# A change to a kernel

A Trainium2 kernel in Tile for eight cores. Each change is traced through the code before it is run; then its result is given, and at the end why.

## The inputs

From the reference program:

~~~python
kernel_name = 'mk_seq_preln_d1_jaxref_r4_8f8f4c'
~~~

The reference program's inputs, by name, type and shape, before any split over the cores:

~~~text
L0_attn_x: bfloat16 [8, 512, 256]
L0_attn_Wqkv_w: bfloat16 [768, 256]
L0_attn_Wqkv_b: bfloat16 [768]
L0_attn_conv_w: bfloat16 [256, 256, 3]
L0_attn_conv_b: bfloat16 [256]
L0_attn_out_w: bfloat16 [256, 256]
L0_attn_out_b: bfloat16 [256]
L0_ffn_wq: bfloat16 [256, 256]
L0_ffn_wk: bfloat16 [256, 256]
L0_ffn_wv: bfloat16 [256, 256]
L0_ffn_wo: bfloat16 [256, 256]
L0_ffn_w_router: bfloat16 [256, 8]
L0_ffn_wg: bfloat16 [8, 256, 704]
L0_ffn_wu: bfloat16 [8, 256, 704]
L0_ffn_wd: bfloat16 [8, 704, 256]
L0_ffn_g1: bfloat16 [256]
L0_ffn_g2: bfloat16 [256]
~~~

## The kernel

This version passes the check below. Lines that stand in the diff are not repeated here, as marked.

~~~python
# ... lines 1 to 3 stand in the diff
BF = DT.bfloat16
F32 = DT.float32
ALU = mybir.AluOpType
ACTF = mybir.ActivationFunctionType
D, NH, HD, S, NE, HID = 256, 16, 16, 512, 8, 704
CAP = 112
LN_EPS, RMS_EPS = 1e-5, 1e-6
def input_shard_spec():
    return {"L0_attn_x": (("core_a", "core_b", "hbm"), None, None)}
def _rope_tables():
    inv = 1.0 / 10000.0 ** (np.arange(0, HD, 2, dtype=np.float32) / HD)
    f = np.einsum("i,j->ij", np.arange(S, dtype=np.float32), inv)
    emb = np.concatenate([f, f], -1)
    cos = np.tile(np.cos(emb).T, (8, 1))
    sin = np.tile(np.sin(emb).T, (8, 1))
    return cos.astype(np.float32), sin.astype(np.float32)
class Kern:
    def __init__(self, tc, ins, outs):
        self.tc, self.nc, self.ins, self.out = tc, tc.nc, ins, outs[0]
    def t(self, shape, dt, name):
        return self.cp.tile(shape, dt, name=name)
    def psum(self, shape, dt, name):
# ... lines 26 to 70 stand in the diff
            g = ins["L0_ffn_wg"][e].rearrange("(t p) h -> p t h", p=128)
            u = ins["L0_ffn_wu"][e].rearrange("(t p) h -> p t h", p=128)
            nc.sync.dma_start(out=w[:, :, 0:HID], in_=g)
# ... lines 74 to 114 stand in the diff
            for kc in range(2):
# ... lines 116 to 122 stand in the diff
            wv = w[:].rearrange("p t (h j) -> p (t h) j", j=HD)
            rv = r[:].rearrange("p t (h j) -> p (t h) j", j=HD)
# ... lines 125 to 130 stand in the diff
    def stats(self, src_blocks, name):
        nc = self.nc
        nb = len(src_blocks)
        mv = self.sp.tile([128, nb, 2], F32, name=name + "_mv")
        for i, s in enumerate(src_blocks):
            st = self.sp.tile([128, 6], F32, name=name + "_st")
# ... lines 137 to 143 stand in the diff
        for fc in range(2):
            for i, s in enumerate(srcs):
                nc.tensor.transpose(ps[:, fc, i * 128:(i + 1) * 128], s[:, fc * 128:(fc + 1) * 128], self.ident[:])
        if scale is None and bias is None:
            nc.vector.tensor_copy(dst, ps[:])
            return
        for fc in range(2):
            if scale is not None:
# ... lines 152 to 171 stand in the diff
            n = nq - u[0][1]
            w = 2 * n * len(u)
            for ft in range(2):
                for rp in range(2):
                    ps = self.pss.tile([128, 2, 512], F32, name="ps_s", tag="s")
                    for j, (kb, qlo) in enumerate(u):
                        for e in range(2):
                            for r in range(2):
                                rg = (rp * 2 + r) * 32
                                c = (j * 2 + e) * n
                                nc.tensor.matmul(
                                    ps[:, r, c:c + n],
                                    lhsT=kks[e][rg:rg + 32, ft, kb * 128:(kb + 1) * 128],
                                    rhs=qT[rg:rg + 32, ft, q0 + qlo:q0 + nq],
                                    start=True, stop=True)
                    p = self.pp.tile([128, 2, len(u), 2, n], BF, name="P", tag=f"P{w}")
                    nc.scalar.activation(
                        p[:].rearrange("p r j e n -> p r (j e n)"), ps[:, :, 0:w], ACTF.Exp, scale=0.25)
                    for j, (kb, qlo) in enumerate(u):
                        if kb * 128 >= q0 + qlo:
                            for r in range(2):
                                v = p[:, r, j, :, 0:128]
                                nc.gpsimd.affine_select(v, v, [[0, 2], [1, 128]], ALU.is_ge, 0.0, base=0, channel_multiplier=-1)
# ... lines 195 to 200 stand in the diff
                for kb in range(qb + 1):
                    p, r, j, e, qlo = P[(hd, kb)]
                    off = (qb - b0) * 128 - qlo
                    nc.tensor.matmul(pv[:, hd, :], lhsT=p[:, r, j, e, off:off + 128], rhs=va[:, kb, hd, :],
# ... lines 205 to 215 stand in the diff
        with ExitStack() as st:
            self.cp = st.enter_context(tc.tile_pool(name="const", bufs=1))
            self.sp = st.enter_context(tc.tile_pool(name="small", bufs=4))
            self.pss = st.enter_context(tc.tile_pool(name="pss", bufs=2, space=bass.MemoryType.PSUM))
            self.pm = st.enter_context(tc.tile_pool(name="pm", bufs=2, space=bass.MemoryType.PSUM))
            self.pu = st.enter_context(tc.tile_pool(name="pu", bufs=2, space=bass.MemoryType.PSUM))
            with tc.tile_pool(name="raw", bufs=1) as self.raw:
                self.load()
            with ExitStack() as s2:
                self.wp = s2.enter_context(tc.tile_pool(name="work", bufs=2, reuse_waits="tile"))
                self.pp = s2.enter_context(tc.tile_pool(name="P", bufs=8, reuse_waits="tile"))
                self.body()
            self.gp = st.enter_context(tc.tile_pool(name="gather", bufs=1, reuse_waits="tile"))
            self.gather()
    def body(self):
        nc = self.nc
        self.rec = self.t([128, 12, NH], F32, "rec")
        self.xT = self.t([128, 2, S], BF, "xT")
        self.qT = self.t([128, 2, S], BF, "qT")
        self.kE = self.t([128, 2, S], BF, "kE")
        self.kO = self.t([128, 2, S], BF, "kO")
        self.va = self.t([128, 4, NH, 17], BF, "va")
        nc.gpsimd.memset(self.va[:, :, :, 16:17], 1.0)
        self.cT = self.t([128, 2, S + 2], BF, "cT")
        nc.gpsimd.memset(self.cT[:, :, 0:1], 0.0)
        nc.gpsimd.memset(self.cT[:, :, S + 1:S + 2], 0.0)
        self.q2T = self.t([128, 2, S], BF, "q2T")
        self.c2T = self.t([128, 2, S], BF, "c2T")
        self.nT = self.t([128, 2, S], BF, "nT")
        self.q3T = self.t([128, 2, S], BF, "q3T")
        self.k3E = self.t([128, 2, S], BF, "k3E")
        self.k3O = self.t([128, 2, S], BF, "k3O")
# ... lines 248 to 283 stand in the diff
        tk = slice(h * 256, h * 256 + 256)
        mv = self.stats([self.x[:, b, :] for b in bs], "l1")
        ve = self.sp.tile([128, 2], F32, name="l1_ve")
        nc.vector.tensor_scalar(ve[:], mv[:, :, 1], LN_EPS, None, ALU.add)
        rs = self.sp.tile([128, 2], F32, name="l1_rs")
        self.rsq(rs[:], ve[:])
        xs = []
        for i, b in enumerate(bs):
# ... lines 292 to 329 stand in the diff
        t0 = h * 256
        for ft in range(2):
            n = 0
            for k in range(3):
                for kc in range(2):
                    nc.tensor.matmul(ps[:, ft, :], lhsT=self.wcT[:, k, kc, ft * 128:(ft + 1) * 128],
# ... lines 336 to 528 stand in the diff
        mine = self.y[:].rearrange("p b d -> p (b d)")
        with tc.collective(replica_groups=[list(range(8))], shared_outs=[every[:]], sems=1) as cc:
            (recv,) = cc.sems
            cc.remote_dma_broadcast_einops(every[:], mine, remote_sem=recv, repeat="R p f -> S p R f")
            cc.wait_inc(recv, 16, acquire=[every[:]])
        for r in range(8):
            (nc.sync if r % 2 else nc.scalar).dma_start(
                out=self.out[r].rearrange("(b p) d -> p b d", p=128),
                in_=every[:, r, :].rearrange("p (b d) -> p b d", d=D))
def kernel(tc, ins, outs):
    Kern(tc, ins, outs).run()
~~~

## The check

Each version is built for the chip and then run in the instruction-level simulator with its race detector on. The run must end, and the outputs must be finite and agree with the reference within bounds. A version can fail by a data race, a semaphore race, a deadlock, NaN or inf, wrong values, a read of memory that it has not written, or a refusal by the build. The simulator fills memory that was never written with NaN and refuses most reads of bytes that still belong to an earlier tile. Tile gives a tile its slot at its first write; tiles of one tag take their slots in the order in which the code first writes them, while other ready work may be reordered; a deadlock over slots is found when the kernel is built.

## Change 1, to the kernel above

~~~diff
--- before.py
+++ after.py
@@ -1,3 +1,4 @@
+import ml_dtypes
 import numpy as np
 from concourse import bass, mybir
 DT = mybir.dt
@@ -26,45 +27,50 @@
         return self.pm.tile(shape, dt, name=name, tag="mm")
     def load(self):
         nc, ins = self.nc, self.ins
+        bf = lambda a: np.asarray(a, np.float32).astype(ml_dtypes.bfloat16)
         x = ins["L0_attn_x"]
         self.x = self.t([128, 4, D], BF, "x")
-        engs = [nc.sync, nc.scalar]
-        for b in range(4):
-            engs[b % 2].dma_start(out=self.x[:, b, :], in_=x[0, b * 128:(b + 1) * 128, :])
-        self.ident = self.t([128, 128], BF, "ident")
-        import ml_dtypes
-        eye = np.eye(128, dtype=np.float32).astype(ml_dtypes.bfloat16)
-        nc.sync.dma_start(out=self.ident[:], in_=nc.inline_tensor(eye, "c_eye")[:, :])
         wqkv = self.raw.tile([128, 6, D], BF, name="wqkv")
         wq_src = ins["L0_attn_Wqkv_w"].rearrange("(t p) i -> p t i", p=128)
+        xs = x[0].rearrange("(b p) d -> p b d", p=128)
+        nc.sync.dma_start(out=self.x[:, 0:2, :], in_=xs[:, 0:2, :])
         nc.scalar.dma_start(out=wqkv[:, 0:4, :], in_=wq_src[:, 0:4, :])
-        nc.sync.dma_start(out=wqkv[:, 4:6, :], in_=wq_src[:, 4:6, :])
-        rows = self.raw.tile([12, 128], BF, name="rows")
-        nc.gpsimd.dma_start(out=rows[0:6, :], in_=ins["L0_attn_Wqkv_b"].rearrange("(t p) -> t p", p=128))
-        nc.gpsimd.dma_start(out=rows[6:8, :], in_=ins["L0_attn_conv_b"].rearrange("(t p) -> t p", p=128))
-        nc.gpsimd.dma_start(out=rows[8:10, :], in_=ins["L0_ffn_g1"].rearrange("(t p) -> t p", p=128))
-        nc.gpsimd.dma_start(out=rows[10:12, :], in_=ins["L0_ffn_g2"].rearrange("(t p) -> t p", p=128))
-        self.outb = self.t([1, D], BF, "outb")
-        nc.gpsimd.dma_start(out=self.outb[:], in_=ins["L0_attn_out_b"].rearrange("(o d) -> o d", o=1))
+        nc.sync.dma_start(out=self.x[:, 2:4, :], in_=xs[:, 2:4, :])
+        rows = self.raw.tile([6, 128], BF, name="rows")
+        nc.sync.dma_start(out=rows[:], in_=ins["L0_attn_Wqkv_b"].rearrange("(t p) -> t p", p=128))
+        nc.scalar.dma_start(out=wqkv[:, 4:6, :], in_=wq_src[:, 4:6, :])
+        self.neghalf = self.t([128, 4], F32, "neghalf")
+        nc.vector.memset(self.neghalf[:], -0.5)
+        warm = self.t([128, 1], F32, "warm")
+        nc.scalar.activation(warm[:], self.neghalf[:, 0:1], ACTF.Exp)
+        self.ones = self.t([128, 128], BF, "ones")
+        nc.vector.memset(self.ones[:], 1.0)
+        self.ident = self.t([128, 128], BF, "ident")
+        nc.gpsimd.affine_select(self.ident[:], self.ones[:], [[1, 128]], ALU.is_equal, 0.0, base=0, channel_multiplier=-1)
+        self.pmask = self.t([128, 2], F32, "pmask")
+        pm = (np.arange(128)[:, None] // 16 % 2 == np.array([[0, 1]])).astype(np.float32)
+        nc.gpsimd.dma_start(out=self.pmask[:], in_=nc.inline_tensor(pm, "c_pm")[:, :])
         convw = self.raw.tile([128, 2, D * 3], BF, name="convw")
         nc.sync.dma_start(out=convw[:], in_=ins["L0_attn_conv_w"].rearrange("(t p) i k -> p t (i k)", p=128))
+        rows2 = self.raw.tile([6, 128], BF, name="rows2")
+        for i, k in enumerate(("L0_attn_conv_b", "L0_ffn_g1", "L0_ffn_g2")):
+            nc.sync.dma_start(out=rows2[2 * i:2 * i + 2, :], in_=ins[k].rearrange("(t p) -> t p", p=128))
         outw = self.raw.tile([128, 2, D], BF, name="outw")
-        nc.scalar.dma_start(out=outw[:], in_=ins["L0_attn_out_w"].rearrange("(t p) i -> p t i", p=128))
+        nc.sync.dma_start(out=outw[:], in_=ins["L0_attn_out_w"].rearrange("(t p) i -> p t i", p=128))
         self.wff = {}
-        for i, k in enumerate(("wq", "wk", "wv", "wo")):
+        for k in ("wq", "wk", "wv", "wo"):
             w = self.t([128, 2, D], BF, "w_" + k)
-            engs[i % 2].dma_start(out=w[:], in_=ins["L0_ffn_" + k].rearrange("(t p) o -> p t o", p=128))
+            nc.sync.dma_start(out=w[:], in_=ins["L0_ffn_" + k].rearrange("(t p) o -> p t o", p=128))
             self.wff[k] = w
         cos, sin = _rope_tables()
         self.cos = self.t([128, S], BF, "cos")
         self.sin = self.t([128, S], BF, "sin")
-        nc.sync.dma_start(out=self.cos[:], in_=nc.inline_tensor(cos.astype(ml_dtypes.bfloat16), "c_cos")[:, :])
-        nc.sync.dma_start(out=self.sin[:], in_=nc.inline_tensor(sin.astype(ml_dtypes.bfloat16), "c_sin")[:, :])
+        nc.sync.dma_start(out=self.cos[:], in_=nc.inline_tensor(bf(cos), "c_cos")[:, :])
+        nc.sync.dma_start(out=self.sin[:], in_=nc.inline_tensor(bf(sin), "c_sin")[:, :])
+        self.outb = self.t([1, D], BF, "outb")
+        nc.sync.dma_start(out=self.outb[:], in_=ins["L0_attn_out_b"].rearrange("(o d) -> o d", o=1))
         self.wr = self.t([128, 2, NE], BF, "wr")
         nc.sync.dma_start(out=self.wr[:], in_=ins["L0_ffn_w_router"].rearrange("(t p) o -> p t o", p=128))
-        tri = np.triu(np.ones((128, 128), np.float32), 1).astype(ml_dtypes.bfloat16)
-        self.tri = self.t([128, 128], BF, "tri")
-        nc.sync.dma_start(out=self.tri[:], in_=nc.inline_tensor(tri, "c_tri")[:, :])
         self.wgu, self.wd = [], []
         for e in range(NE):
             w = self.t([128, 2, 2 * HID], BF, f"wgu{e}")
@@ -74,41 +80,41 @@
             nc.sync.dma_start(out=w[:, :, HID:HID + 64], in_=u[:, :, 640:HID])
             nc.sync.dma_start(out=w[:, :, HID + 64:2 * HID], in_=u[:, :, 0:640])
             wd = self.t([128, 6, D], BF, f"wd{e}")
-            nc.gpsimd.memset(wd[64:128, 5, :], 0.0)
             nc.sync.dma_start(out=wd[:, 0:5, :], in_=ins["L0_ffn_wd"][e][0:640].rearrange("(t p) o -> p t o", p=128))
             nc.sync.dma_start(out=wd[0:64, 5, :], in_=ins["L0_ffn_wd"][e][640:HID])
             self.wgu.append(w)
             self.wd.append(wd)
-        self.neghalf = self.t([128, 4], F32, "neghalf")
-        nc.gpsimd.memset(self.neghalf[:], -0.5)
-        self.ones = self.t([128, 128], BF, "ones")
-        nc.vector.memset(self.ones[:], 1.0)
-        pm = (np.arange(128)[:, None] // 16 % 2 == np.array([[0, 1]])).astype(np.float32)
-        self.pmask = self.t([128, 2], F32, "pmask")
-        nc.scalar.dma_start(out=self.pmask[:], in_=nc.inline_tensor(pm, "c_pm")[:, :])
+        self.wqkT = self.t([128, 4, 2, 128], BF, "wqkT")
+        for ts in ((0, 2), (1, 3)):
+            ps = self.psum([128, 2, 2, 128], BF, "ps_wqk")
+            for i, t in enumerate(ts):
+                for kc in range(2):
+                    nc.tensor.transpose(ps[:, i, kc, :], wqkv[:, t, kc * 128:(kc + 1) * 128], self.ident[:])
+            nc.scalar.copy(self.wqkT[:, ts[0]:ts[1] + 1:2], ps[:])
+        self.cols = self.t([128, 6], F32, "cols")
+        ps = self.psum([128, 6], BF, "ps_cols")
+        nc.tensor.transpose(ps[:], rows[:], self.ident[0:6, 0:6])
+        nc.scalar.copy(self.cols[:], ps[:])
+        self.wvT = self.t([128, 2, D], BF, "wvT")
+        ps = self.psum([128, 2, D], BF, "ps_wv")
+        for kc in range(2):
+            for t in range(2):
+                nc.tensor.transpose(ps[:, kc, t * 128:(t + 1) * 128], wqkv[:, 4 + t, kc * 128:(kc + 1) * 128], self.ident[:])
+        nc.scalar.copy(self.wvT[:], ps[:])
+        self.raws = (convw, outw, rows2)
+    def load2(self):
+        nc = self.nc
+        convw, outw, rows2 = self.raws
+        self.tri = self.t([128, 128], BF, "tri")
+        nc.gpsimd.affine_select(self.tri[:], self.ones[:], [[1, 128]], ALU.is_ge, 0.0, base=0, channel_multiplier=-1)
         self.iota_c = self.t([128, CAP], BF, "iota_c")
-        nc.gpsimd.iota(self.iota_c[:], [[1, CAP]], base=0, channel_multiplier=0, allow_small_or_imprecise_dtypes=True)
+        nc.gpsimd.iota(self.iota_c[:], [[1, CAP]], base=1, channel_multiplier=0, allow_small_or_imprecise_dtypes=True)
         self.iota_e = self.t([128, NE], F32, "iota_e")
         nc.gpsimd.iota(self.iota_e[:], [[1, NE]], base=0, channel_multiplier=0, allow_small_or_imprecise_dtypes=True)
-        self.cols = self.t([128, 12], F32, "cols")
-        ps = self.psum([128, 12], BF, "ps_cols")
-        nc.tensor.transpose(ps[:], rows[:], self.ident[0:12, 0:12])
-        nc.vector.tensor_copy(self.cols[:], ps[:])
-        self.wqkT = self.t([128, 2, 4, 128], BF, "wqkT")
-        ps = self.psum([128, 2, 4, 128], BF, "ps_wqk")
-        for kc in range(2):
-            for t in range(4):
-                nc.tensor.transpose(ps[:, kc, t, :], wqkv[:, t, kc * 128:(kc + 1) * 128], self.ident[:])
-        nc.scalar.copy(self.wqkT[:], ps[:])
-        self.wvT = self.t([128, 2, D], BF, "wvT")
-        self.woT = self.t([128, 2, D], BF, "woT")
-        ps = self.psum([128, 2, 2, D], BF, "ps_wvo")
-        for kc in range(2):
-            for t in range(2):
-                nc.tensor.transpose(ps[:, 0, kc, t * 128:(t + 1) * 128], wqkv[:, 4 + t, kc * 128:(kc + 1) * 128], self.ident[:])
-                nc.tensor.transpose(ps[:, 1, kc, t * 128:(t + 1) * 128], outw[:, t, kc * 128:(kc + 1) * 128], self.ident[:])
-        nc.scalar.copy(self.wvT[:], ps[:, 0])
-        nc.scalar.copy(self.woT[:], ps[:, 1])
+        self.cols2 = self.t([128, 6], F32, "cols2")
+        ps = self.psum([128, 6], BF, "ps_cols2")
+        nc.tensor.transpose(ps[:], rows2[:], self.ident[0:6, 0:6])
+        nc.vector.tensor_copy(self.cols2[:], ps[:])
         self.wcT = self.t([128, 3, 2, D], BF, "wcT")
         for k in range(3):
             ps = self.psum([128, 2, D], BF, "ps_wc")
@@ -116,7 +122,13 @@
                 for t in range(2):
                     src = convw[:, t, :].rearrange("p (i k) -> p i k", k=3)[:, kc * 128:(kc + 1) * 128, k]
                     nc.tensor.transpose(ps[:, kc, t * 128:(t + 1) * 128], src, self.ident[:])
-            nc.scalar.copy(self.wcT[:, k], ps[:])
+            nc.vector.tensor_copy(self.wcT[:, k], ps[:])
+        self.woT = self.t([128, 2, D], BF, "woT")
+        ps = self.psum([128, 2, D], BF, "ps_wo")
+        for kc in range(2):
+            for t in range(2):
+                nc.tensor.transpose(ps[:, kc, t * 128:(t + 1) * 128], outw[:, t, kc * 128:(kc + 1) * 128], self.ident[:])
+        nc.vector.tensor_copy(self.woT[:], ps[:])
         for k in ("wq", "wk"):
             w = self.wff[k]
             r = self.t([128, 2, D], BF, "r_" + k)
@@ -125,6 +137,10 @@
             nc.gpsimd.tensor_scalar(rv[:, :, 0:8], wv[:, :, 8:16], -1.0, None, ALU.mult)
             nc.gpsimd.tensor_copy(rv[:, :, 8:16], wv[:, :, 0:8])
             self.wff[k + "r"] = r
+        for e in range(NE):
+            nc.gpsimd.memset(self.wd[e][64:128, 5, :], 0.0)
+        for hb in self.hbuf:
+            nc.gpsimd.memset(hb[64:128, 5, :], 0.0)
     def rsq(self, dst, src):
         n = src.shape[1]
         self.nc.gpsimd.tensor_tensor(dst, src, self.neghalf[:, 0:n], ALU.pow)
@@ -137,7 +153,7 @@
             nc.vector.bn_stats(st[:], s)
             nc.vector.bn_aggr(mv[:, i, :], st[:])
         return mv
-    def to_feat(self, srcs, dst, h, scale=None, bias=None):
+    def to_feat(self, srcs, dst, scale=None, bias=None):
         nc = self.nc
         nb = len(srcs)
         ps = self.psum([128, 2, nb * 128], BF, "ps_tr")
@@ -152,20 +168,17 @@
                 nc.vector.tensor_scalar(dst[:, fc, :], ps[:, fc, :], scale[:, fc:fc + 1], None, ALU.mult)
             else:
                 nc.vector.tensor_scalar(dst[:, fc, :], ps[:, fc, :], bias[:, fc:fc + 1], None, ALU.add)
-    def attn(self, qT, kE, kO, va, blocks, idx, ctx_out):
+    def att_s(self, qT, kE, kO, blocks, idx):
         nc = self.nc
         b0, nb = blocks[0], len(blocks)
         nq = nb * 128
         q0 = b0 * 128
-        P = {}
+        P = self.P[idx, b0] = {}
         kks = (kE, kO)
-        units, kb = [], 0
         last = b0 + nb - 1
         if nb == 1:
             kbs = list(range(last + 1))
-            while kbs:
-                units.append([(k, 0) for k in kbs[:2]])
-                kbs = kbs[2:]
+            units = [[(k, 0) for k in kbs[i:i + 2]] for i in range(0, len(kbs), 2)]
         else:
             units = [[(k, max(0, (k - b0) * 128))] for k in range(last + 1)]
         for u in units:
@@ -195,6 +208,11 @@
                         for r in range(2):
                             for e in range(2):
                                 P[(ft * 8 + (rp * 2 + r) * 2 + e, kb)] = (p, r, j, e, qlo)
+    def att_pv(self, va, blocks, idx, dst, bias=None):
+        nc = self.nc
+        b0 = blocks[0]
+        P = self.P.pop((idx, b0))
+        ctxs = []
         for qb in blocks:
             pv = self.psum([128, NH, 17], F32, "ps_pv")
             for hd in range(NH):
@@ -205,11 +223,11 @@
                                      start=(kb == 0), stop=(kb == qb))
             rec = self.rec[:, idx * 4 + qb, :]
             nc.vector.reciprocal(rec, pv[:, :, 16])
-            ctx = ctx_out(qb)
+            ctx = self.wp.tile([128, D], BF, name="ctx")[:]
             nc.vector.tensor_tensor(ctx.rearrange("p (h d) -> p h d", d=HD), pv[:, :, 0:16],
                                     rec.unsqueeze(2).to_broadcast([128, NH, HD]), ALU.mult)
-    def ctx_tile(self, qb):
-        return self.wp.tile([128, D], BF, name="ctx")[:]
+            ctxs.append(ctx)
+        self.to_feat(ctxs, dst, bias=bias)
     def run(self):
         tc, nc = self.tc, self.nc
         from contextlib import ExitStack
@@ -248,36 +266,51 @@
         self.va3 = self.t([128, 4, NH, 17], BF, "va3")
         nc.gpsimd.memset(self.va3[:, :, :, 16:17], 1.0)
         self.c3T = self.t([128, 2, S], BF, "c3T")
-        self.n2T = self.t([128, 2, S], BF, "n2T")
         self.x1 = self.t([128, 4, D], F32, "x1")
         self.z = self.t([128, 4, D], F32, "z")
-        self.hh = self.z
-        self.rr = self.x1
-        self.n2 = self.t([128, 4, D], BF, "n2")
         self.y = self.t([128, 4, D], BF, "y")
         self.hbuf = [self.t([128, 6, CAP], BF, f"hbuf{i}") for i in range(2)]
-        for hb in self.hbuf:
-            nc.gpsimd.memset(hb[64:128, 5, :], 0.0)
+        self.P = {}
         G = ((0, 1), (2,), (3,))
-        for h in range(2):
-            self.ln1_qkv(h)
-        self.attn1(G[0])
-        self.attn1(G[1])
+        vb = self.cols[:, 4:6]
+        ts = lambda b: slice(b[0] * 128, b[-1] * 128 + 128)
+        ts1 = lambda b: slice(b[0] * 128 + 1, b[-1] * 128 + 129)
+        def s1(g): self.att_s(self.qT, self.kE, self.kO, G[g], 0)
+        def s2(g): self.att_s(self.q2T, self.kE, self.kO, G[g], 1)
+        def s3(g): self.att_s(self.q3T, self.k3E, self.k3O, G[g], 2)
+        def pv1(g): self.att_pv(self.va, G[g], 0, self.cT[:, :, ts1(G[g])], vb)
+        def pv2(g): self.att_pv(self.va, G[g], 1, self.c2T[:, :, ts(G[g])], vb)
+        def pv3(g): self.att_pv(self.va3, G[g], 2, self.c3T[:, :, ts(G[g])])
+        self.ln1_qkv(0)
+        s1(0)
+        self.ln1_qkv(1)
+        s1(1)
+        self.load2()
+        pv1(0)
+        s1(2)
+        pv1(1)
         self.conv(0)
-        self.attn1(G[2])
-        self.attn2(G[0])
+        s2(0)
+        pv1(2)
         self.conv(1)
-        self.mid(0)
-        self.attn2(G[1])
-        self.attn2(G[2])
-        self.attn3(G[0])
-        self.mid(1)
-        self.route(0)
-        self.moe(0)
-        self.attn3(G[1])
-        self.attn3(G[2])
-        self.route(1)
-        self.moe(1)
+        s2(1)
+        pv2(0)
+        self.mid(G[0])
+        s2(2)
+        pv2(1)
+        self.mid(G[1])
+        s3(0)
+        pv2(2)
+        self.mid(G[2])
+        s3(1)
+        pv3(0)
+        r0 = self.route((0, 1))
+        s3(2)
+        pv3(1)
+        self.moe((0, 1), r0, False)
+        pv3(2)
+        r1 = self.route((2, 3))
+        self.moe((2, 3), r1, True)
     def ln1_qkv(self, h):
         nc = self.nc
         bs = (2 * h, 2 * h + 1)
@@ -292,38 +325,27 @@
             xn = self.wp.tile([128, D], BF, name="xn")
             nc.vector.tensor_scalar(xn[:], self.x[:, b, :], mv[:, i, 0:1], rs[:, i:i + 1], ALU.subtract, ALU.mult)
             xs.append(xn)
-        self.to_feat(xs, self.xT[:, :, tk], h)
-        for qk in range(2):
+        self.to_feat(xs, self.xT[:, :, tk])
+        for ft in range(2):
             ps = self.psum([128, 2, 256], F32, "ps_qk")
-            for ft in range(2):
+            for qk in range(2):
                 for kc in range(2):
-                    nc.tensor.matmul(ps[:, ft, :], lhsT=self.wqkT[:, kc, qk * 2 + ft, :], rhs=self.xT[:, kc, tk],
+                    nc.tensor.matmul(ps[:, qk, :], lhsT=self.wqkT[:, qk * 2 + ft, kc, :], rhs=self.xT[:, kc, tk],
                                      start=(kc == 0), stop=(kc == 1))
-            for ft in range(2):
-                b = self.cols[:, qk * 2 + ft:qk * 2 + ft + 1]
-                if qk == 0:
-                    nc.scalar.activation(self.qT[:, ft, tk], ps[:, ft, :], ACTF.Identity, bias=b)
-                else:
-                    nc.vector.tensor_scalar(self.kE[:, ft, tk], ps[:, ft, :], b, self.pmask[:, 0:1], ALU.add, ALU.mult)
-                    nc.vector.tensor_scalar(self.kO[:, ft, tk], ps[:, ft, :], b, self.pmask[:, 1:2], ALU.add, ALU.mult)
-        self.vproj(self.xT, self.wvT, self.va, h)
-    def vproj(self, xT, w, va, h):
-        nc = self.nc
-        ps = self.psum([128, 2, D], F32, "ps_v")
-        for i in range(2):
-            b = 2 * h + i
+            b = lambda qk: self.cols[:, qk * 2 + ft:qk * 2 + ft + 1]
+            nc.scalar.activation(self.qT[:, ft, tk], ps[:, 0, :], ACTF.Identity, bias=b(0))
+            nc.vector.tensor_scalar(self.kE[:, ft, tk], ps[:, 1, :], b(1), self.pmask[:, 0:1], ALU.add, ALU.mult)
+            nc.vector.tensor_scalar(self.kO[:, ft, tk], ps[:, 1, :], b(1), self.pmask[:, 1:2], ALU.add, ALU.mult)
+        self.vproj(self.xT, self.wvT, self.va, bs)
+    def vproj(self, xT, w, va, bs):
+        nc = self.nc
+        nb = len(bs)
+        ps = self.psum([128, nb, D], F32, "ps_v")
+        for i, b in enumerate(bs):
             for kc in range(2):
                 nc.tensor.matmul(ps[:, i, :], lhsT=xT[:, kc, b * 128:(b + 1) * 128], rhs=w[:, kc, :],
                                  start=(kc == 0), stop=(kc == 1))
-        nc.vector.tensor_copy(va[:, 2 * h:2 * h + 2, :, 0:16], ps[:].rearrange("p b (h d) -> p b h d", d=HD))
-    def attn1(self, blocks):
-        ctx = {}
-        def out(qb):
-            ctx[qb] = self.ctx_tile(qb)
-            return ctx[qb]
-        self.attn(self.qT, self.kE, self.kO, self.va, blocks, 0, out)
-        t0 = blocks[0] * 128
-        self.to_feat([ctx[b] for b in blocks], self.cT[:, :, 1 + t0:1 + t0 + 128 * len(blocks)], 0, bias=self.cols[:, 4:6])
+        nc.vector.tensor_copy(va[:, bs[0]:bs[0] + nb, :, 0:16], ps[:].rearrange("p b (h d) -> p b h d", d=HD))
     def conv(self, h):
         nc = self.nc
         ps = self.psum([128, 2, 256], F32, "ps_cv")
@@ -336,193 +358,206 @@
                                      rhs=self.cT[:, kc, t0 + k:t0 + k + 256], start=(n == 0), stop=(n == 5))
                     n += 1
         for ft in range(2):
-            nc.vector.tensor_scalar(self.q2T[:, ft, t0:t0 + 256], ps[:, ft, :], self.cols[:, 6 + ft:7 + ft], None, ALU.add)
-    def attn2(self, blocks):
-        ctx = {}
-        def out(qb):
-            ctx[qb] = self.ctx_tile(qb)
-            return ctx[qb]
-        self.attn(self.q2T, self.kE, self.kO, self.va, blocks, 1, out)
-        t0 = blocks[0] * 128
-        self.to_feat([ctx[b] for b in blocks], self.c2T[:, :, t0:t0 + 128 * len(blocks)], 0, bias=self.cols[:, 4:6])
-    def mid(self, h):
-        nc = self.nc
-        bs = (2 * h, 2 * h + 1)
-        tk = slice(h * 256, h * 256 + 256)
-        ps = self.psum([128, 2, D], F32, "ps_o")
-        for i, b in enumerate(bs):
+            nc.vector.tensor_scalar(self.q2T[:, ft, t0:t0 + 256], ps[:, ft, :], self.cols2[:, ft:ft + 1], None, ALU.add)
+    def mid(self, bs):
+        nc = self.nc
+        nb = len(bs)
+        b2 = slice(bs[0], bs[0] + nb)
+        nt = nb * 128
+        tk = slice(bs[0] * 128, bs[0] * 128 + nt)
+        ps = self.psum([128, nb, D], F32, "ps_o")
+        for i, b in enumerate(bs):
+            nc.tensor.matmul(ps[:, i, :], lhsT=self.ones[0:1, :], rhs=self.outb[:], start=True, stop=False)
             for fc in range(2):
                 nc.tensor.matmul(ps[:, i, :], lhsT=self.c2T[:, fc, b * 128:(b + 1) * 128], rhs=self.woT[:, fc, :],
-                                 start=(fc == 0), stop=False)
-            nc.tensor.matmul(ps[:, i, :], lhsT=self.ones[0:1, :], rhs=self.outb[:], start=False, stop=True)
-        nc.vector.tensor_tensor(self.x1[:, bs[0]:bs[1] + 1, :], ps[:], self.x[:, bs[0]:bs[1] + 1, :], ALU.add)
+                                 start=False, stop=(fc == 1))
+        nc.vector.tensor_tensor(self.x1[:, b2, :], ps[:], self.x[:, b2, :], ALU.add)
         mv = self.stats([self.x1[:, b, :] for b in bs], "l2")
-        ve = self.sp.tile([128, 4], F32, name="l2_ve")
-        rv = self.sp.tile([128, 2], F32, name="l2_rv")
-        nc.vector.tensor_scalar(ve[:, 0:2], mv[:, :, 1], LN_EPS, None, ALU.add)
-        nc.vector.reciprocal(rv[:], ve[:, 0:2])
+        ve = self.sp.tile([128, 2, nb], F32, name="l2_ve")
+        rv = self.sp.tile([128, nb], F32, name="l2_rv")
+        nc.vector.tensor_scalar(ve[:, 0, :], mv[:, :, 1], LN_EPS, None, ALU.add)
+        nc.vector.reciprocal(rv[:], ve[:, 0, :])
         nc.vector.tensor_tensor(rv[:], rv[:], mv[:, :, 1], ALU.mult)
-        nc.vector.tensor_scalar(ve[:, 2:4], rv[:], RMS_EPS, None, ALU.add)
-        rs = self.sp.tile([128, 4], F32, name="l2_rs")
-        self.rsq(rs[:], ve[:])
+        nc.vector.tensor_scalar(ve[:, 1, :], rv[:], RMS_EPS, None, ALU.add)
+        rs = self.sp.tile([128, 2 * nb], F32, name="l2_rs")
+        self.rsq(rs[:], ve[:].rearrange("p a b -> p (a b)"))
         ns = []
         for i, b in enumerate(bs):
             nc.vector.tensor_scalar(self.z[:, b, :], self.x1[:, b, :], mv[:, i, 0:1], rs[:, i:i + 1], ALU.subtract, ALU.mult)
             n1 = self.wp.tile([128, D], BF, name="n1")
-            nc.vector.tensor_scalar(n1[:], self.z[:, b, :], rs[:, 2 + i:3 + i], None, ALU.mult)
+            nc.vector.tensor_scalar(n1[:], self.z[:, b, :], rs[:, nb + i:nb + i + 1], None, ALU.mult)
             ns.append(n1)
-        self.to_feat(ns, self.nT[:, :, tk], h, scale=self.cols[:, 8:10])
+        nc.gpsimd.tensor_tensor(self.x1[:, b2, :], self.x1[:, b2, :], self.z[:, b2, :], ALU.add)
+        self.to_feat(ns, self.nT[:, :, tk], scale=self.cols2[:, 2:4])
         for nm in ("wq", "wk"):
             tt = []
             for v, tab in ((nm, self.cos), (nm + "r", self.sin)):
-                ps = self.psum([128, 2, 256], F32, "ps_qk3")
+                ps = self.psum([128, 2, nt], F32, "ps_qk3")
                 for ft in range(2):
                     for kc in range(2):
                         nc.tensor.matmul(ps[:, ft, :], lhsT=self.wff[v][:, kc, ft * 128:(ft + 1) * 128],
                                          rhs=self.nT[:, kc, tk], start=(kc == 0), stop=(kc == 1))
-                t = self.wp.tile([128, 2, 256], BF, name="rope_" + v)
-                nc.vector.tensor_tensor(t[:], ps[:], tab[:, tk].unsqueeze(1).to_broadcast([128, 2, 256]), ALU.mult)
+                t = self.wp.tile([128, 2, nt], BF, name="rope_" + v, tag=f"rope_{v}{nb}")
+                nc.vector.tensor_tensor(t[:], ps[:], tab[:, tk].unsqueeze(1).to_broadcast([128, 2, nt]), ALU.mult)
                 tt.append(t)
             if nm == "wq":
                 nc.vector.tensor_tensor(self.q3T[:, :, tk], tt[0][:], tt[1][:], ALU.add)
             else:
-                k3 = self.wp.tile([128, 2, 256], BF, name="k3")
+                k3 = self.wp.tile([128, 2, nt], BF, name="k3", tag=f"k3{nb}")
                 nc.vector.tensor_tensor(k3[:], tt[0][:], tt[1][:], ALU.add)
                 nc.vector.tensor_scalar(self.k3E[:, :, tk], k3[:], self.pmask[:, 0:1], None, ALU.mult)
                 nc.vector.tensor_scalar(self.k3O[:, :, tk], k3[:], self.pmask[:, 1:2], None, ALU.mult)
-        self.vproj(self.nT, self.wff["wv"], self.va3, h)
-    def attn3(self, blocks):
-        ctx = {}
-        def out(qb):
-            ctx[qb] = self.ctx_tile(qb)
-            return ctx[qb]
-        self.attn(self.q3T, self.k3E, self.k3O, self.va3, blocks, 2, out)
-        t0 = blocks[0] * 128
-        self.to_feat([ctx[b] for b in blocks], self.c3T[:, :, t0:t0 + 128 * len(blocks)], 0)
-    def route(self, h):
-        nc = self.nc
-        bs = (2 * h, 2 * h + 1)
-        b2 = slice(bs[0], bs[1] + 1)
-        tk = slice(h * 256, h * 256 + 256)
-        ps = self.psum([128, 2, D], F32, "ps_o3")
+        self.vproj(self.nT, self.wff["wv"], self.va3, bs)
+    def route(self, bs):
+        nc = self.nc
+        nb = len(bs)
+        b2 = slice(bs[0], bs[0] + nb)
+        bc = lambda ap, shape: ap.to_broadcast(shape)
+        hb = self.wp.tile([128, nb, D], BF, name="hb")
+        ps = self.psum([128, nb, D], F32, "ps_o3")
         for i, b in enumerate(bs):
             for fc in range(2):
                 nc.tensor.matmul(ps[:, i, :], lhsT=self.c3T[:, fc, b * 128:(b + 1) * 128], rhs=self.wff["wo"][:, fc, :],
                                  start=(fc == 0), stop=(fc == 1))
-        nc.vector.tensor_tensor(self.hh[:, b2, :], ps[:], self.z[:, b2, :], ALU.add)
-        nc.gpsimd.tensor_tensor(self.rr[:, b2, :], self.hh[:, b2, :], self.x1[:, b2, :], ALU.add)
-        mv = self.stats([self.hh[:, b, :] for b in bs], "l3")
-        ms = self.sp.tile([128, 2], F32, name="l3_ms")
+            nc.vector.tensor_tensor(hb[:, i, :], ps[:, i, :], self.z[:, b, :], ALU.add)
+        hT = self.wp.tile([128, 2, nb * 128], BF, name="hT")
+        self.to_feat([hb[:, i, :] for i in range(nb)], hT[:], scale=self.cols2[:, 4:6])
+        pl = self.psum([128, nb, NE], F32, "ps_lg")
+        for i, b in enumerate(bs):
+            for fc in range(2):
+                nc.tensor.matmul(pl[:, i, :], lhsT=hT[:, fc, i * 128:(i + 1) * 128], rhs=self.wr[:, fc, :],
+                                 start=(fc == 0), stop=(fc == 1))
+        lg = self.sp.tile([128, nb, NE], F32, name="lg")
+        nc.vector.tensor_copy(lg[:], pl[:])
+        mx = self.sp.tile([128, nb, 8], F32, name="mx")
+        mk = self.sp.tile([128, nb, NE], BF, name="mk")
+        for i in range(nb):
+            nc.vector.max(mx[:, i, :], lg[:, i, :])
+        nc.vector.tensor_tensor(mk[:], lg[:], bc(mx[:, :, 1:2], [128, nb, NE]), ALU.is_ge)
+        pp = self.psum([128, nb, NE], F32, "ps_pos")
+        for i in range(nb):
+            for k in range(i + 1):
+                nc.tensor.matmul(pp[:, i, :], lhsT=(self.tri if k == i else self.ones)[:], rhs=mk[:, k, :],
+                                 start=(k == 0), stop=(k == i))
+        pos = self.sp.tile([128, nb, NE], BF, name="pos")
+        nc.vector.tensor_tensor(pos[:], pp[:], mk[:], ALU.mult)
+        sel = self.wp.tile([128, nb, NE, CAP], BF, name="sel", tag="sel", bufs=1)
+        for i in range(nb):
+            nc.vector.tensor_tensor(sel[:, i], self.iota_c[:].unsqueeze(1).to_broadcast([128, NE, CAP]),
+                                    bc(pos[:, i, :].unsqueeze(2), [128, NE, CAP]), ALU.is_equal)
+        mv = self.stats([hb[:, i, :] for i in range(nb)], "l3")
+        ms = self.sp.tile([128, nb], F32, name="l3_ms")
         nc.vector.tensor_tensor(ms[:], mv[:, :, 0], mv[:, :, 0], ALU.mult)
         nc.vector.scalar_tensor_tensor(ms[:], ms[:], RMS_EPS, mv[:, :, 1], ALU.add, ALU.add)
-        rs = self.sp.tile([128, 2], F32, name="l3_rs")
+        rs = self.sp.tile([128, nb], F32, name="l3_rs")
         self.rsq(rs[:], ms[:])
-        for i, b in enumerate(bs):
-            nc.vector.tensor_scalar(self.n2[:, b, :], self.hh[:, b, :], rs[:, i:i + 1], None, ALU.mult)
-        self.to_feat([self.n2[:, b, :] for b in bs], self.n2T[:, :, tk], h, scale=self.cols[:, 10:12])
-        pl = self.psum([128, 2, NE], F32, "ps_lg")
-        for i, b in enumerate(bs):
+        n2 = self.wp.tile([128, nb, D], BF, name="n2")
+        for i in range(nb):
+            nc.vector.tensor_scalar(n2[:, i, :], hb[:, i, :], rs[:, i:i + 1], None, ALU.mult)
+        xe = self.wp.tile([128, 2, NE, CAP], BF, name="xe", tag="xe", bufs=2)
+        for eg in range(2):
             for fc in range(2):
-                nc.tensor.matmul(pl[:, i, :], lhsT=self.n2T[:, fc, b * 128:(b + 1) * 128], rhs=self.wr[:, fc, :],
-                                 start=(fc == 0), stop=(fc == 1))
-        lg = self.sp.tile([128, 2, NE], F32, name="lg")
-        nc.vector.tensor_copy(lg[:], pl[:])
-        mx = self.sp.tile([128, 2, 8], F32, name="mx")
-        ix = self.sp.tile([128, 2, 8], DT.uint32, name="ix")
-        for i in range(2):
-            nc.vector.max_with_indices(mx[:, i, :], ix[:, i, :], lg[:, i, :])
-        fx = self.sp.tile([128, 2, 2], F32, name="fx")
+                pd = self.psum([128, 4, CAP], F32, "ps_d")
+                for i in range(nb):
+                    nc.tensor.matmul(pd[:], lhsT=n2[:, i, fc * 128:(fc + 1) * 128], rhs=sel[:, i, eg * 4:eg * 4 + 4, :],
+                                     start=(i == 0), stop=(i == nb - 1))
+                nc.vector.tensor_scalar(xe[:, fc, eg * 4:eg * 4 + 4, :], pd[:], self.cols2[:, 4 + fc:5 + fc], None, ALU.mult)
+        ix = self.sp.tile([128, nb, 8], DT.uint32, name="ix")
+        for i in range(nb):
+            nc.vector.max_index(ix[:, i, :], mx[:, i, :], lg[:, i, :])
+        fx = self.sp.tile([128, nb, 2], F32, name="fx")
         nc.vector.tensor_copy(fx[:], ix[:, :, 0:2])
-        dl = self.sp.tile([128, 2], F32, name="dl")
+        dl = self.sp.tile([128, nb], F32, name="dl")
         nc.vector.tensor_tensor(dl[:], mx[:, :, 1], mx[:, :, 0], ALU.subtract)
-        ew = self.sp.tile([128, 2, 2], F32, name="ew")
+        nc.vector.tensor_tensor(dl[:], dl[:], rs[:], ALU.mult)
+        ew = self.sp.tile([128, nb, 2], F32, name="ew")
         nc.scalar.activation(ew[:, :, 1], dl[:], ACTF.Exp)
-        dn = self.sp.tile([128, 2], F32, name="dn")
+        dn = self.sp.tile([128, nb], F32, name="dn")
         nc.vector.tensor_scalar(dn[:], ew[:, :, 1], 1.0, None, ALU.add)
         nc.vector.reciprocal(ew[:, :, 0], dn[:])
         nc.vector.tensor_tensor(ew[:, :, 1], ew[:, :, 1], ew[:, :, 0], ALU.mult)
         oh = []
-        ie = self.iota_e[:].unsqueeze(1).to_broadcast([128, 2, NE])
+        ie = self.iota_e[:].unsqueeze(1).to_broadcast([128, nb, NE])
         for j in range(2):
-            o = self.sp.tile([128, 2, NE], F32, name=f"oh{j}")
-            nc.vector.tensor_tensor(o[:], ie, fx[:, :, j:j + 1].to_broadcast([128, 2, NE]), ALU.is_equal)
+            o = self.sp.tile([128, nb, NE], F32, name=f"oh{j}")
+            nc.vector.tensor_tensor(o[:], ie, bc(fx[:, :, j:j + 1], [128, nb, NE]), ALU.is_equal)
+            nc.vector.tensor_tensor(o[:], o[:], bc(ew[:, :, j:j + 1], [128, nb, NE]), ALU.mult)
             oh.append(o)
-        mk = self.sp.tile([128, 2, NE], BF, name="mk")
-        nc.vector.tensor_tensor(mk[:], oh[0][:], oh[1][:], ALU.add)
-        pp = self.psum([128, 2, NE], F32, "ps_pos")
-        nc.tensor.matmul(pp[:, 0, :], lhsT=self.tri[:], rhs=mk[:, 0, :], start=True, stop=True)
-        nc.tensor.matmul(pp[:, 1, :], lhsT=self.tri[:], rhs=mk[:, 1, :], start=True, stop=False)
-        nc.tensor.matmul(pp[:, 1, :], lhsT=self.ones[:], rhs=mk[:, 0, :], start=False, stop=True)
-        pos = self.sp.tile([128, 2, NE], F32, name="pos")
-        nc.vector.scalar_tensor_tensor(pos[:], pp[:], 1.0, mk[:], ALU.add, ALU.mult)
-        nc.vector.tensor_scalar(pos[:], pos[:], -1.0, None, ALU.add)
-        wt = self.sp.tile([128, 2, NE], F32, name="wt")
-        wb = self.sp.tile([128, 2, NE], BF, name="wb")
-        for j in range(2):
-            nc.vector.tensor_tensor(oh[j][:], oh[j][:], ew[:, :, j:j + 1].to_broadcast([128, 2, NE]), ALU.mult)
+        wb = self.sp.tile([128, nb, NE], BF, name="wb")
         nc.vector.tensor_tensor(wb[:], oh[0][:], oh[1][:], ALU.add)
-        sel = self.wp.tile([128, 2, NE, CAP], BF, name="sel", tag="sel", bufs=1)
-        for i in range(2):
-            for e in range(NE):
-                nc.vector.tensor_scalar(sel[:, i, e, :], self.iota_c[:], pos[:, i, e:e + 1], None, ALU.is_equal)
         pw = self.psum([CAP, NE], F32, "ps_ws")
         for e in range(NE):
-            for i in range(2):
-                nc.tensor.matmul(pw[:, e:e + 1], lhsT=sel[:, i, e, :], rhs=wb[:, i, e:e + 1], start=(i == 0), stop=(i == 1))
+            for i in range(nb):
+                nc.tensor.matmul(pw[:, e:e + 1], lhsT=sel[:, i, e, :], rhs=wb[:, i, e:e + 1], start=(i == 0), stop=(i == nb - 1))
         ws = self.sp.tile([CAP, NE], F32, name="ws")
-        nc.vector.tensor_scalar(ws[:], pw[:], 0.5, None, ALU.mult)
-        xe = self.wp.tile([128, 2, NE, CAP], BF, name="xe", tag="xe", bufs=2)
+        nc.vector.tensor_copy(ws[:], pw[:])
+        selT = self.wp.tile([CAP, NE, nb, 128], BF, name="selT", tag="selT", bufs=2)
         for eg in range(2):
-            for fc in range(2):
-                pd = self.psum([128, 4, CAP], F32, "ps_d")
-                for i, b in enumerate(bs):
-                    nc.tensor.matmul(pd[:], lhsT=self.n2[:, b, fc * 128:(fc + 1) * 128], rhs=sel[:, i, eg * 4:eg * 4 + 4, :],
-                                     start=(i == 0), stop=(i == 1))
-                nc.vector.tensor_scalar(xe[:, fc, eg * 4:eg * 4 + 4, :], pd[:], self.cols[:, 10 + fc:11 + fc], None, ALU.mult)
-        selT = self.wp.tile([CAP, NE, 2, 128], BF, name="selT", tag="selT", bufs=2)
-        for eg in range(2):
-            pt = self.psum([CAP, 4, 2, 128], BF, "ps_st")
+            pt = self.psum([CAP, 4, nb, 128], BF, "ps_st")
             for e4 in range(4):
-                for i in range(2):
+                for i in range(nb):
                     nc.tensor.transpose(pt[:, e4, i, :], sel[:, i, eg * 4 + e4, :], self.ident[:])
             nc.vector.tensor_copy(selT[:, eg * 4:eg * 4 + 4], pt[:])
-        self.r = (xe, selT, ws)
-    def moe(self, h):
-        nc = self.nc
-        xe, selT, ws = self.r
-        bs = (2 * h, 2 * h + 1)
+        return xe, selT, ws
+    def moe(self, bs, r, tail):
+        nc = self.nc
+        xe, selT, ws = r
+        if not tail:
+            nc.vector.tensor_scalar(ws[:], ws[:], 0.5, None, ALU.mult)
         eo = self.wp.tile([CAP, NE, D], BF, name="eo", tag="eo", bufs=2)
         for e in range(NE):
             w = self.wgu[e]
             hb = self.hbuf[e % 2]
-            def up(ps, slot, c0):
+            def up(dst, c0):
                 for kc in range(2):
-                    nc.tensor.matmul(ps[:, slot, :], lhsT=w[:, kc, c0:c0 + 128], rhs=xe[:, kc, e, :],
-                                     start=(kc == 0), stop=(kc == 1))
-            parts = (((0, 1), (0, 1)), ((2, 3), (2, 3)), ((4, 5), (4,)))
-            for gs, us in parts:
-                ps = self.pu.tile([128, 4, CAP], F32, name="ps_u", tag="u")
-                for s, j in enumerate(gs):
-                    up(ps, s, 128 * j)
-                for s, j in enumerate(us):
-                    up(ps, 2 + s, 768 + 128 * j)
-                th = self.wp.tile([128, 2, CAP], BF, name="th")
-                nc.scalar.activation(th[:], ps[:, 0:2, :], ACTF.Tanh, scale=0.5)
-                a = self.wp.tile([128, 2, CAP], BF, name="a")
-                nc.vector.scalar_tensor_tensor(a[:], th[:], 1.0, ps[:, 0:2, :], ALU.add, ALU.mult)
-                nu = len(us)
-                nc.vector.tensor_tensor(hb[:, gs[0]:gs[0] + nu, :], a[:, 0:nu, :], ps[:, 2:2 + nu, :], ALU.mult)
-                if nu == 1:
-                    nc.vector.tensor_tensor(hb[0:64, 5, :], a[0:64, 1, :], ps[64:128, 1, :], ALU.mult)
+                    nc.tensor.matmul(dst, lhsT=w[:, kc, c0:c0 + 128], rhs=xe[:, kc, e, :], start=(kc == 0), stop=(kc == 1))
+            if tail:
+                ps = self.pss.tile([128, 2, 512], F32, name="ps_s", tag="s")
+                for j in range(4):
+                    up(ps[:, 0, j * CAP:(j + 1) * CAP], 128 * j)
+                for j in range(4):
+                    up(ps[:, 1, j * CAP:(j + 1) * CAP], 768 + 128 * j)
+                pt = self.pu.tile([128, 4, CAP], F32, name="ps_u", tag="u")
+                up(pt[:, 0, :], 512)
+                up(pt[:, 1, :], 640)
+                up(pt[:, 2, :], 1280)
+                sg = self.wp.tile([128, 6, CAP], BF, name="sg")
+                nc.scalar.activation(sg[:, 0:4, :].rearrange("p a b -> p (a b)"), ps[:, 0, 0:4 * CAP], ACTF.Silu)
+                nc.scalar.activation(sg[:, 4:6, :], pt[:, 0:2, :], ACTF.Silu)
+                nc.vector.tensor_tensor(hb[:, 0:4, :].rearrange("p a b -> p (a b)"), sg[:, 0:4, :].rearrange("p a b -> p (a b)"),
+                                        ps[:, 1, 0:4 * CAP], ALU.mult)
+                nc.vector.tensor_tensor(hb[:, 4, :], sg[:, 4, :], pt[:, 2, :], ALU.mult)
+                nc.vector.tensor_tensor(hb[0:64, 5, :], sg[0:64, 5, :], pt[64:128, 1, :], ALU.mult)
+            else:
+                for gs, us in (((0, 1), (0, 1)), ((2, 3), (2, 3)), ((4, 5), (4,))):
+                    ps = self.pu.tile([128, 4, CAP], F32, name="ps_u", tag="u")
+                    for s, j in enumerate(gs):
+                        up(ps[:, s, :], 128 * j)
+                    for s, j in enumerate(us):
+                        up(ps[:, 2 + s, :], 768 + 128 * j)
+                    th = self.wp.tile([128, 2, CAP], BF, name="th")
+                    nc.scalar.activation(th[:], ps[:, 0:2, :], ACTF.Tanh, scale=0.5)
+                    a = self.wp.tile([128, 2, CAP], BF, name="a")
+                    nc.vector.scalar_tensor_tensor(a[:], th[:], 1.0, ps[:, 0:2, :], ALU.add, ALU.mult)
+                    nu = len(us)
+                    nc.vector.tensor_tensor(hb[:, gs[0]:gs[0] + nu, :], a[:, 0:nu, :], ps[:, 2:2 + nu, :], ALU.mult)
+                    if nu == 1:
+                        nc.vector.tensor_tensor(hb[0:64, 5, :], a[0:64, 1, :], ps[64:128, 1, :], ALU.mult)
             pe = self.psum([CAP, D], F32, "ps_e")
             for j in range(6):
                 nc.tensor.matmul(pe[:], lhsT=hb[:, j, :], rhs=self.wd[e][:, j, :], start=(j == 0), stop=(j == 5))
-            nc.vector.tensor_scalar(eo[:, e, :], pe[:], ws[:, e:e + 1], None, ALU.mult)
-        po = self.psum([128, 2, D], F32, "ps_y")
-        for i, b in enumerate(bs):
+            if tail:
+                nc.scalar.mul(eo[:, e, :], pe[:], ws[:, e:e + 1])
+            else:
+                nc.vector.tensor_scalar(eo[:, e, :], pe[:], ws[:, e:e + 1], None, ALU.mult)
+        for i, b in enumerate(bs):
+            po = self.psum([128, D], F32, "ps_y")
+            for fc in range(2):
+                nc.tensor.matmul(po[:], lhsT=self.c3T[:, fc, b * 128:(b + 1) * 128], rhs=self.wff["wo"][:, fc, :],
+                                 start=(fc == 0), stop=False)
             for e in range(NE):
-                nc.tensor.matmul(po[:, i, :], lhsT=selT[:, e, i, :], rhs=eo[:, e, :], start=(e == 0), stop=(e == NE - 1))
-            nc.vector.tensor_tensor(self.y[:, b, :], po[:, i, :], self.rr[:, b, :], ALU.add)
+                nc.tensor.matmul(po[:], lhsT=selT[:, e, i, :], rhs=eo[:, e, :], start=False, stop=(e == NE - 1))
+            nc.vector.tensor_tensor(self.y[:, b, :], po[:], self.x1[:, b, :], ALU.add)
     def gather(self):
         tc, nc = self.tc, self.nc
         every = self.gp.tile([128, 8, 4 * D], BF, name="every")
~~~

### Trace

1. The diff, hunk by hunk.
- `load`: x, Wqkv and bias DMAs regrouped; `ident` built by `affine_select`; `rows` split into `rows`/`rows2`; wqkT relaid to [128, 4, 2, 128]; `self.raws` kept.
- New `load2`: `tri`, `iota_c` from base 1, `cols2`, `wcT`, `woT`, rotated wq/wk, memsets of `wd` and `hbuf` tails.
- `attn` split into `att_s` (fills `self.P`) and `att_pv`; tag P{w}, 8 buffers.
- `body`: new interleaving of scores, PV, conv, mid, route and moe.
- `mid` by group of one or two blocks; x1 += z in place.
- `route`: bf16 `hb`, logits before normalisation, inclusive positions.
- `moe`: a tail form with Silu in a `pss` tile; the output projection joins the ps_y accumulation.

2. Constants. `ident` keeps ones where j - p = 0, so it is the identity. `ones` is memset before it is read. The `affine_select` operands are SBUF, which GpSimd may touch. `ts[0]:ts[1] + 1:2` gives 0:3:2 = {0, 2}, then 1:4:2 = {1, 3}; the destination is [128, 2, 2, 128], as is `ps`. The reader takes `self.wqkT[:, qk * 2 + ft, kc, :]`, which matches. `ps_wqk` is 1024 bytes per partition, under one bank.

3. Column indices. `cols` holds q bias 0:2, k bias 2:4 and v bias 4:6; `vb` is 4:6. `cols2` holds conv_b 0:2, g1 2:4 and g2 4:6; conv reads `ft`, mid 2:4, route 4:6 and `4 + fc`. All agree. The transposes have 6 columns, an even count of 2-byte elements, so the paired-slot write described for PE transposes in the Trainium skill's page on PSUM leaves each element at its address.

4. Is a raw tile read after its pool closes? `run` still has `with tc.tile_pool(name="raw", bufs=1) as self.raw:` around `self.load()` alone, and no hunk touches it. `load2` is called from `body`, after `work` and `P` open, and transposes `rows2[:]`, `convw` and `outw`. This is the riskiest move. Two things decide it: whether a release waits for these late readers, and whether early tiles of `work` sit on their bytes.

5. The release is per tile and depends on all accessors, produced after tracing, so the reads in `load2` count among them. `work` and `P` carry `reuse_waits="tile"`. Could that close a cycle? Before `load2` the only `work` tile written is `xn` (512 bytes, two slots = 1024), in `ln1_qkv`. If the pools overlay from one base in order of first use, `wqkv` (6 × 256 × 2 = 3072 bytes) lies first, and `xn` falls inside it. `wqkv` is last read by `load`'s transposes. `ctx` and `n1` take the next 2048 bytes; `rope_*` comes at 3072 and above, and is first written in `mid`, after `load2`.

6. `P` tiles are written by s1(0) before `load2`. Do they lie on `convw`? `work` alone holds `xe` 2 × 3584 and `selT` 2 × 4096 bytes, more than the roughly 8 KiB of raw. With `P` laid after `work` it clears the raw bytes. Under that layout no instruction before `load2` waits on `convw`, `outw` or `rows2`, so there is no cycle and no overwrite. The builder's own check on a closed pool is not printed; that leaves a real doubt.

7. P slots. s1(0): units n = 256 and n = 128, so four P512 and four P256. s1(1): kbs 0, 1, 2 give one P512 unit and one P256 unit, four each; both tags stand at 8. pv1(0) frees four of each. s1(2) needs eight P512: four get slots, four wait for pv1(1), later in the code. Does pv1(1) need s1(2)? It reads `P` of key (0, 2) and `va`, and its `mm` tiles have no s1(2) tile between. Ready work may be reordered, so it runs and releases them.

8. Middle trip: s2(0) wants four P512 while s1(2) holds eight; pv1(2) follows and its preceding `mm` user is conv(0), which needs no s2 result. Last trips: s3(0) waits for pv2(2), s3(2) for pv3(1); each follows with no dependent `mm` tile between. Blocked scores hold only `pss` slots, which pv does not use. No cycle.

9. Data order. conv(0) reads cT columns 0 to 257; column 257 is token 256, written by pv1(1), called before it. conv(1) reads up to column 513 after pv1(2); that edge was memset. s1(1) comes after `ln1_qkv(1)`. mid(G[1]) reads c2T block 2 after pv2(1).

10. `mid`: `ve` is [128, 2, nb], flattened to at most four columns, and `neghalf` has four. The x1 += z add follows the stats and z reads. With nb = 1 the rope tags differ by size. The ones × outb matmul now opens each accumulation group, and each group finishes before the next starts in that bank.

11. Positions. `tri` keeps j - p >= 0, an inclusive count; `pos` = count × mask is 0 when unselected, while `iota_c` runs 1 to 112. Slot c matches the old c - 1. Values up to 256 are exact in bf16. For block 1, `ones` sums block 0 and `tri` closes the sum.

12. Values. Logits use `hb` × g2 unnormalised; `dl` is multiplied by `rs`, and a positive scale keeps the ranking. y = attention projection + experts + (x1 + z); attention projection + (x1 + z) is the former `rr` sum. `ws` gets 0.5 only for the tanh form; Silu needs none.

13. Tail. Gate blocks 0–3 fill bank 0 of `ps` to 448 of 512 columns, up blocks bank 1; `pt` holds columns 512, 640 and 1280. The last 64 up columns sit in partitions 64–127 of block 5, read as `pt[64:128, 1, :]`. `hb[64:128, 5, :]` is zeroed in `load2` and the `wd` tail too, before the first moe. PSUM tags remain 4 + 2 + 2 = 8 banks. Each VectorE op has at most one PSUM tensor input.

14. Weighing. Arithmetic, indices and slots close. The riskiest access is `convw[:, t, :]` read in `load2` after the raw pool's `with`; it closes by the release depending on all accessors with `reuse_waits="tile"`, and by `xn` being the only earlier `work` tile. A refusal or stale read there would be the first failure if that reading is wrong. The forecast is a pass, held moderately.

Verdict before the run: it passes the check (chance of passing: 60 in 100).

### Result

The version was refused by the build.

~~~text
ValueError: Not enough space for pool "P" with 24 kb per partition, max_allocated=0 in MemoryType.SB. There was 20.75 kb per partition left
Pool allocated at kernel.py:275
~~~

## Trying a fix

Pool `P` asks for 24 KiB per partition and finds 20.75. The 24 belong to `P`, unchanged by the diff: tag P512 takes 2048 bytes and P256 1024, with 8 buffers each, so 16 + 8 KiB. The excess lies in the pools below it. Step 6 compared layouts but never totalled them. `mid` now runs with `nb` 2 and 1, and `tag=f"rope_{v}{nb}"` gives each of four rope names two tags, 2 x 1024 plus 2 x 512 bytes; `k3` does the same. The size-1 sets alone cost 5 x 1024 = 5120 bytes. A repair must supply 3.25 KiB, 3328 bytes. Tiles of one tag share slots of the largest size, so one tag per name returns all 5120 bytes. Cutting the eight `P` buffers would tighten the score pipeline that the new order in `body` relies on.

~~~diff
--- before.py
+++ after.py
@@ -398,5 +398,5 @@
                         nc.tensor.matmul(ps[:, ft, :], lhsT=self.wff[v][:, kc, ft * 128:(ft + 1) * 128],
                                          rhs=self.nT[:, kc, tk], start=(kc == 0), stop=(kc == 1))
-                t = self.wp.tile([128, 2, nt], BF, name="rope_" + v, tag=f"rope_{v}{nb}")
+                t = self.wp.tile([128, 2, nt], BF, name="rope_" + v, tag="rope_" + v)
                 nc.vector.tensor_tensor(t[:], ps[:], tab[:, tk].unsqueeze(1).to_broadcast([128, 2, nt]), ALU.mult)
                 tt.append(t)
@@ -404,5 +404,5 @@
                 nc.vector.tensor_tensor(self.q3T[:, :, tk], tt[0][:], tt[1][:], ALU.add)
             else:
-                k3 = self.wp.tile([128, 2, nt], BF, name="k3", tag=f"k3{nb}")
+                k3 = self.wp.tile([128, 2, nt], BF, name="k3", tag="k3")
                 nc.vector.tensor_tensor(k3[:], tt[0][:], tt[1][:], ALU.add)
                 nc.vector.tensor_scalar(self.k3E[:, :, tk], k3[:], self.pmask[:, 0:1], None, ALU.mult)
~~~

The room for `P` rises from 20.75 to 25.75 KiB against 24. Each rope tag and `k3` has two slots for three `mid` calls; the third waits only for consumers in `mid(G[0])`, which nothing later holds up, so no cycle arises. The remaining danger is what the refusal hid: `load2` reading raw tiles after their pool closed, the order of `P` slots, and routing on bf16 `hb`. A pass is likelier than not. Chance of passing: 71 in 100.

The patched version deadlocked.

~~~text
concourse.bass_interp.DeadlockException: Deadlock detected!
Core 0, ins I-234, BassTilePoolBoundary (release boundary of pool raw) from kernel.py::240 deadlocked waiting for instruction I-529, InstMatmult from kernel.py::124 to complete in instruction I-234
Core 0, ins I-234, BassTilePoolBoundary (release boundary of pool raw) from kernel.py::240 deadlocked waiting for instruction I-523, InstMatmult from kernel.py::124 to complete in instruction I-234
Core 0, ins I-234, BassTilePoolBoundary (release boundary of pool raw) from kernel.py::240 deadlocked waiting for instruction I-536, InstMatmult from kernel.py::130 to complete in instruction I-234
Core 0, ins I-234, BassTilePoolBoundary (release boundary of pool raw) from kernel.py::240 deadlocked waiting for instruction I-511, InstMatmult from kernel.py::116 to complete in instruction I-234
[cut]
~~~

### A second try, on top of the first

The space fault is gone, and one that it hid shows. The release boundary of `raw`, I-234, from the pool's lines in `run`, waits for matmuls I-511, I-523, I-529 and I-536. Lines 116, 124 and 130 are `load2`'s transposes of `rows2`, `convw` and `outw`, traced after the pool closed. The boundary stands ahead of work they need, so each waits for the other; the message is cut. Step 5 expected only per-tile waits. The change set this off by keeping these tiles in `self.raws`. They must outlive `raw`: put them in the constant pool, 3072 + 256 + 1024 = 4352 bytes. Only 1792 are spare. One `eo` buffer instead of two returns 4096, leaving 1536. Moving the transposes back into `load` would undo their deferral.

~~~diff
--- before.py
+++ after.py
@@ -51,10 +51,10 @@
         pm = (np.arange(128)[:, None] // 16 % 2 == np.array([[0, 1]])).astype(np.float32)
         nc.gpsimd.dma_start(out=self.pmask[:], in_=nc.inline_tensor(pm, "c_pm")[:, :])
-        convw = self.raw.tile([128, 2, D * 3], BF, name="convw")
+        convw = self.t([128, 2, D * 3], BF, "convw")
         nc.sync.dma_start(out=convw[:], in_=ins["L0_attn_conv_w"].rearrange("(t p) i k -> p t (i k)", p=128))
-        rows2 = self.raw.tile([6, 128], BF, name="rows2")
+        rows2 = self.t([6, 128], BF, "rows2")
         for i, k in enumerate(("L0_attn_conv_b", "L0_ffn_g1", "L0_ffn_g2")):
             nc.sync.dma_start(out=rows2[2 * i:2 * i + 2, :], in_=ins[k].rearrange("(t p) -> t p", p=128))
-        outw = self.raw.tile([128, 2, D], BF, name="outw")
+        outw = self.t([128, 2, D], BF, "outw")
         nc.sync.dma_start(out=outw[:], in_=ins["L0_attn_out_w"].rearrange("(t p) i -> p t i", p=128))
         self.wff = {}
@@ -505,5 +505,5 @@
         if not tail:
             nc.vector.tensor_scalar(ws[:], ws[:], 0.5, None, ALU.mult)
-        eo = self.wp.tile([CAP, NE, D], BF, name="eo", tag="eo", bufs=2)
+        eo = self.wp.tile([CAP, NE, D], BF, name="eo", tag="eo", bufs=1)
         for e in range(NE):
             w = self.wgu[e]
~~~

Only `wqkv` and `rows` stay in `raw`, and `load` reads both before the boundary. The total leaves 1536 bytes beside `P`. The second `moe` waits for the first one's `ps_y` matmuls, which precede it in code and need nothing of it, so one `eo` slot closes no cycle. What remains is a fault the deadlock hid, in `P` slot order or in the values of the new routing. A pass is likely. Chance of passing: 80 in 100.

The patched version passed the check.

The last run passes the check; the patched version was not run on a chip. The patch cures both faults: `P` fits, and no reader of `raw` follows its boundary. It gives up the second `eo` slot and the separate one-block tags, and holds 4352 bytes for the whole kernel. The first try's two hunks ran without the others, and the space refusal did not come back. The second try's two hunks ran only together, but by the count above the move of 4352 bytes does not fit in 1792 without the `eo` cut. One buffer each for `hb`, `hT` and `n2` would return 3072 bytes, enough instead of the `eo` cut.

## Why change 1 failed

The rule that decides the first fault is that a pool must fit what the pools below it leave, and it comes from the build's message. The two-tag `rope` and `k3` names are one part of the growth. `hb`, `hT` and `n2` add 2048 bytes each to `work` and `sg` adds 2688, so `work` grows by 13952 in all, while dropping the constants `n2T` and `n2` returns 4096. The Trainium skill's SBUF page calls about 208 KiB per partition usable. Before the change `mid` ran on two blocks at a time, with one size per name.

The second rule comes from the deadlock message: the release boundary of `raw` waits for every access to the pool's tiles, even one traced after the `with`. `reuse_waits="tile"` on the later pools did not remove it. What held those matmuls back in turn is not in the printed part of the message; that the boundary stands ahead of work they need is inferred from its place in the code. Before the change all transposes of raw tiles stood in `load`, inside the `with`.

On a chip. The build refuses this version, so no program exists and nothing reaches a chip.

The trace in hindsight. No step visited the SBUF total. Step 13 added up PSUM banks only, and step 6 let `P` lie "after `work`" without asking whether 24 KiB remained there. Step 10 noticed that "with nb = 1 the rope tags differ by size" but did not draw the cost: each new tag reserves its own two buffers. Summing `self.t` shapes, the `work` tags and the `small` tags against about 208 KiB would have shown roughly 21 KiB left for a 24 KiB pool.

Steps 4 to 6 and 14 picked the right place for the second fault. Step 5 counted the reads in `load2` among the accessors, but took the wait to be per tile. Step 6 then found "no cycle" from the overlap of bytes, and step 14 expected "a refusal or stale read". The first try's run showed a deadlock at the pool's boundary instead. Asking what else the boundary of `raw` holds back, whatever the layout, would have found it. The slot counts in steps 7 and 8 hold on recount.

To carry over. When a change adds tile names or makes a tag depend on a size, multiply each new tag by its `bufs` and sum all the open pools against the usable SBUF per partition, since every distinct tag holds its own slots. When it moves a reader, check that the reader still stands before its pool closes.
